# A change to a kernel

A Trainium2 kernel in raw Bass. Each change is traced through the code before it is run; then its result is given, and at the end why.

## The inputs

From the reference program:

~~~python
kernel_name = 'mk_xattn_ffn_d1_seqx_r4_51124d'
_drawn_inputs = setup_inputs
def setup_inputs(seed: int=0):
    np.random.seed(seed)
    _w = jnp.asarray
    def _rec_inputs():
        import jax
        import jax.numpy as jnp
        _rk = jax.random.key(seed)
        x = 7.22e-05 + 1 * jax.random.normal(jax.random.fold_in(_rk, 1), (2, 1024, 256), jnp.float32)
        _lenS = 1024 - jax.random.randint(jax.random.fold_in(_rk, 7), (2,), 0, max(1, 1024 // 4) + 1, jnp.int32)
        _lenS2 = 77 - jax.random.randint(jax.random.fold_in(_rk, 8), (2,), 0, max(1, 77 // 4) + 1, jnp.int32)
        _ctx_1024P = jax.random.normal(jax.random.fold_in(_rk, 11), (2, 16, 256), jnp.float32)
        _ctx_1024c = jax.random.dirichlet(jax.random.fold_in(_rk, 511), 0.3 * jnp.ones((16,), jnp.float32), (2, 77))
        _ctx_1024t = jnp.einsum('bsk,bkd->bsd', _ctx_1024c, _ctx_1024P)
        _ctx_1024t = _ctx_1024t * jax.lax.rsqrt(jnp.mean(jnp.square(_ctx_1024t)) + 1e-12) * 0.953939
        ctx_1024 = 4.13588e-05 + 0.999923 * (_ctx_1024t + 0.3 * jax.random.normal(jax.random.fold_in(_rk, 611), (2, 77, 256), jnp.float32))
        return (x, ctx_1024)
    x, ctx_1024 = _rec_inputs()
    def _L0_xattn_setup():
        import jax, jax.numpy as jnp
        import numpy as np
        N_HEAD = 16
        key = jax.random.key(seed)
        ks = jax.random.split(key, 5)
        b, l, d = (4, 512, 256)
        dh = d // N_HEAD
        return {'q': jax.random.normal(ks[0], (b, l, d), dtype=jnp.float32), 'kv': jax.random.normal(ks[1], (b, l, d), dtype=jnp.float32), 'Wq': jax.random.normal(ks[2], (d, d), dtype=jnp.float32) * 0.02, 'Wkv': jax.random.normal(ks[3], (2 * dh, d), dtype=jnp.float32) * 0.02, 'Wc': jax.random.normal(ks[4], (d, d), dtype=jnp.float32) * 0.02}
    _L0_xattn_all = _L0_xattn_setup()
    _L0_xattn_in = {k: v for k, v in _L0_xattn_all.items() if k in ('Wq', 'Wkv', 'Wc')}
    del _L0_xattn_all
    def _L0_ffn_setup():
        import jax, jax.numpy as jnp
        import numpy as np
        HIDDEN = 256
        INTER = 512
        NUM_EXPERTS = 8
        TOPK = 2
        STD = 0.02
        key = jax.random.key(seed)
        k1, k2, k3, k4 = jax.random.split(key, 4)
        return {'hidden_states': jax.random.normal(k1, (1, 512, HIDDEN), dtype=jnp.float32), 'w1': jax.random.normal(k2, (NUM_EXPERTS, 2 * INTER, HIDDEN), dtype=jnp.float32) * STD, 'w2': jax.random.normal(k3, (NUM_EXPERTS, HIDDEN, INTER), dtype=jnp.float32) * STD, 'router_w': jax.random.normal(k4, (NUM_EXPERTS, HIDDEN), dtype=jnp.float32) * STD}
    _L0_ffn_all = _L0_ffn_setup()
    _L0_ffn_in = {k: v for k, v in _L0_ffn_all.items() if k in ('w1', 'w2', 'router_w')}
    del _L0_ffn_all
    return {'x': x, 'ctx_1024': ctx_1024, 'L0_xattn_Wq': _L0_xattn_in['Wq'], 'L0_xattn_Wkv': _L0_xattn_in['Wkv'], 'L0_xattn_Wc': _L0_xattn_in['Wc'], 'L0_ffn_w1': _L0_ffn_in['w1'], 'L0_ffn_w2': _L0_ffn_in['w2'], 'L0_ffn_router_w': _L0_ffn_in['router_w']}
def setup_inputs(seed=0):
    import zlib
    import numpy as np
    out = dict(_drawn_inputs(seed))
    spreads = {}
    factors = {'L0_xattn_Wq': 8.0, 'L0_ffn_w1': 8.0, 'L0_ffn_w2': 8.0, 'L0_ffn_router_w': 8.0}
    for name, (base, spread) in spreads.items():
        noise = np.random.default_rng([zlib.crc32(name.encode()), seed]).standard_normal(out[name].shape)
        drawn = base * np.exp(spread * noise) if base else spread * noise
        out[name] = jnp.asarray(drawn.astype(out[name].dtype))
    for name, factor in factors.items():
        out[name] = (out[name] * factor).astype(out[name].dtype)
    return out
~~~

## The kernel

This version passes the check below. Parts that the changes do not touch are left out, as marked.

~~~python
from contextlib import ExitStack
import concourse.bass as bass
from concourse import mybir
F32 = mybir.dt.float32
F32R = mybir.dt.float32r
F16 = mybir.dt.float16
BF16 = mybir.dt.bfloat16
I32 = mybir.dt.int32
U32 = mybir.dt.uint32
ALU = mybir.AluOpType
ACT = mybir.ActivationFunctionType
AX = mybir.AxisListType
ds = bass.ds
P = 128
D = 256
DC = D // P
B = 2
S = 1024
T = B * S // P
HT = 4
QW = HT * P
NH = T // HT
NK = 77
H = 16
DH = D // H
SX = NK + 8
RW = D + 8
E = 8
FI = 512
FC = FI // P
BLK = 2 * S * B // P + E - 1
GR = 4
LAST = (BLK - 1) // GR
# ... lines 34 to 40 left out
EPS = 1e-5
assert DH ** -0.5 == SCALE and NC % LR == 0 and T * E == P
# ... lines 43 to 53 stand in the diff
def build(nc, x, ctxT, Wq, WqT, WkvT, Wc, WcT, routerT, w, out):
    rows = nc.dram_tensor("rows", [(T + 1) * P, RW], F32).ap()
    lows = nc.dram_tensor("lows", [NC, P, CW], BF16).ap()
    with ExitStack() as ctx:
        def sb(name, shape, dt=F32):
            return ctx.enter_context(nc.sbuf_tensor(name, shape, dt))
        def sem(name):
            return ctx.enter_context(nc.semaphore(name))
        ps = ctx.enter_context(nc.psum_tensor("ps", [P, 8, 512], F32))
# ... lines 63 to 70 stand in the diff
        k128 = sb("k128", [P, T])
        desc = sb("desc", [P, NK])
        half = sb("half", [P, HT])
        cum = sb("cum", [P, E, E])
        lt8 = sb("lt8", [P, E, E])
# ... lines 76 to 82 stand in the diff
        WC = sb("WC", [P, DC, RW])
        GT = sb("GT", [P, DC, B, SX])
        WKV = sb("WKV", [P, DC, 2 * DH])
        RT = sb("RT", [P, DC, E])
        kT = sb("kT", [P, B, NK])
        vv = sb("vv", [NK, B, DH])
        kb = sb("kb", [P, B, 2, HT, NK], F32R)
        vc = sb("vc", [NK, B, 32])
        cc = sb("cc", [NK, B])
        f0 = sb("f0", [P, 1])
        k0 = sb("k0", [P, 1])
        st = sb("st", [P, T, 6])
        mv = sb("mv", [P, T, 2])
        ve = sb("ve", [P, T])
        rs = sb("rs", [P, T])
        sd = sb("sd", [P, T])
        ng = sb("ng", [P, T])
        nm = sb("nm", [P, T])
        xn = sb("xn", [P, HT, D])
        m8 = sb("m8", [P, HT, 8])
        i8 = sb("i8", [P, HT, 8], U32)
        i8f = sb("i8f", [P, HT])
        oh = sb("oh", [P, T, NK], BF16)
        x0 = sb("x0", [P, T, E])
        mx = sb("mx", [P, HT, P])
        mT = sb("mT", [P, QW], F32R)
        pT = sb("pT", [P, 8, QW])
        uT = sb("uT", [P, 2, QW])
        rden = sb("rden", [P, HT, 4])
        oT = sb("oT", [P, HT, DC, P])
        g2 = sb("g2", [P, HT, E])
# ... lines 114 to 119 stand in the diff
        j8 = sb("j8", [P, HT, 8], U32)
        ef = sb("ef", [P, 2, HT])
        o12 = sb("o12", [P, 2, HT, E])
        pr = sb("pr", [P, 2, HT, E])
        cnt = sb("cnt", [P, HT, E], BF16)
        csum = sb("csum", [P, E])
        runs = sb("runs", [P, NH + 1, E], BF16)
# ... lines 127 to 130 left out
        sloti = sb("sloti", [P, 2 * HT], I32)
        bki = sb("bki", [P, 2 * HT], I32)
        rmi = sb("rmi", [P, 2 * HT], I32)
        rmf = sb("rmf", [P, 2 * HT])
        colf = sb("colf", [P, 2 * HT])
        tab = sb("tab", [P, P], F16)
        nb = sb("nb", [P, E])
        end = sb("end", [P, E])
        pickb = sb("pickb", [P, BLK], F16)
        eb = sb("eb", [P, BLK], I32)
        idx = sb("idx", [P, BLK], U32)
# ... lines 142 to 147 left out
        W1lo = sb("W1lo", [P, E * WC1, CW], BF16)
        qh, ql = qhl[:, :, 0], qhl[:, :, 1]
        pT1 = pT[:].rearrange("p n q -> p (n q)")
        xT = pT1[:, 2 * QW:2 * QW + 2 * DC * QW].rearrange("p (a c q) -> p a c q", a=2, c=DC)
        on = xn
        ones_f = mx[:, 0, :]
        WKR = oT[:, 0]
        oT1 = oT[:].rearrange("p t c q -> p (t c q)")
        pk, un, kp, k1 = (oT1[:, DC * P + n * NK:DC * P + (n + 1) * NK] for n in range(4))
        oh1 = oh[:].rearrange("p t n -> p (t n)")
        bval = oh1[:, 0:2 * HT * P].bitcast(F16).rearrange("p (n q) -> p n q", q=P)
        xyb = oh1[:, 0:D + FI]
        asel = WQT[:].rearrange("p c d -> p (c d)").bitcast(F16).rearrange("p (n q) -> p n q", q=P)
        ebc, ebn = (pT1[:, n * BLK * E:(n + 1) * BLK * E].rearrange("p (b e) -> p b e", e=E) for n in range(2))
        ebf, first, colb, tokp, idf = (pT1[:, 2 * BLK * E + n * BLK:2 * BLK * E + (n + 1) * BLK] for n in range(5))
        ce = pT1[:, 2 * BLK * E + 5 * BLK:2 * BLK * E + 5 * BLK + E * T].rearrange("p (e t) -> p e t", t=T)
# ... lines 164 to 166 left out
        CT = pT1[:, DC * D:DC * (D + B * NK)].rearrange("p (c n) -> p c n", c=DC)
        xg = xr
        x_hi, x_lo = kb1[:, 0:D], kb1[:, D:2 * D]
        y_hi, y_lo = mT[:], kb1[:, 2 * D:2 * D + FI]
        x_b = xyb[:, 0:D]
        y_b = xyb[:, D:D + FI]
        W2lo = X[:].rearrange("p t d -> p (t d)").bitcast(BF16).rearrange("p (n w) -> p n w", w=CW)
# ... lines 174 to 188 left out
        consts = sem("consts")
# ... lines 190 to 214 left out
        ql_ok = sem("ql_ok")
        cnt_mm = sem("cnt_mm")
        mask = sem("mask")
        kb_ok = sem("kb_ok")
        l1_mm = sem("l1_mm")
        mx_ok = sem("mx_ok")
        mx_rep = sem("mx_rep")
        mx_tr = sem("mx_tr")
        mT_ok = sem("mT_ok")
        l2_mm = sem("l2_mm")
        ex_ok = sem("ex_ok")
# ... lines 226 to 233 left out
        x2_ok = sem("x2_ok")
        g2_ok = sem("g2_ok")
        st2_ok = sem("st2_ok")
# ... lines 237 to 242 stand in the diff
        exr_ok = sem("exr_ok")
        rows_ok = sem("rows_ok")
        rows_out = sem("rows_out")
# ... lines 246 to 251 left out
        sl_ok = sem("sl_ok")
        hot_ok = sem("hot_ok")
        tab_mm = sem("tab_mm")
        tab_ok = sem("tab_ok")
        tot_mm = sem("tot_mm")
        rt_l = sem("rt_l")
        pickb_ok = sem("pickb_ok")
        idx_mm = sem("idx_mm")
# ... lines 260 to 278 left out
        def _(sp):
            for u in range(NH):
                sp.dma_start(X[:, u * HT:(u + 1) * HT, :], x[u * QW:(u + 1) * QW, :].rearrange("(t p) d -> p t d", p=P)
                             ).then_inc(x_in[u], 16)
                if u == 1:
                    sp.dma_start(WCN[:, :, 0:D], Wc.rearrange("(c p) n -> p c n", p=P)).then_inc(wc_in, 16)
                    sp.dma_start(WQT[:], WqT.rearrange("(c p) n -> p c n", p=P)).then_inc(wqt_in, 16)
            sp.dma_start(WC[:, :, 0:D], WcT.rearrange("(c p) n -> p c n", p=P)).then_inc(wc_in, 16)
            for e in range(E):
                sp.dma_start(raw[:, 2 + e * EC:2 + (e + 1) * EC, :], w[e * EC:(e + 1) * EC].rearrange("n p w -> p n w")
                             ).then_inc(raw_in[e], 16)
            sp.wait_ge(pad_ok, 1)
            sp.dma_start(rows[T * P:(T + 1) * P, :], xr[:, 0, :]).then_inc(rows_out, 16)
            sp.dma_start(out[T * P:(T + 1) * P, :], xr[:, 0, 0:D]).then_inc(rows_out, 16)
            def keep_lows(start, stop):
                for n in range(start, stop):
                    sp.wait_ge(low_ok, n + 1)
                    sp.dma_start(lows[n], low[:, n % LR, :]).then_inc(low_out[n % LR], 16)
            def keep_residual(v):
                sp.wait_ge(x2_ok, (v + 1) * HT)
                sp.dma_start(out[v * QW:(v + 1) * QW, :].rearrange("(t p) d -> p t d", p=P),
# ... lines 300 to 305 stand in the diff
                for j in range(LR):
                    sp.wait_ge(low_out[j], 16 * ((e + 1) * EC // LR))
            def inner_lows(v):
                sp.wait_ge(l2_mm, (v + 1) * STEPS)
                for e in range(2 * v, 2 * v + 2):
                    stored(e)
                    sp.dma_start(W1lo[:, e * WC1:(e + 1) * WC1, :],
                                 lows[e * EC:e * EC + WC1].rearrange("n p w -> p n w")).then_inc(low_in, 16)
            def outer_lows(v):
                sp.wait_ge(x2_out, 16 * (v + 1))
                sp.wait_ge(xn2_ok, (v + 1) * HT)
                for e in range(2 * v, 2 * v + 2):
                    stored(e)
                    sp.dma_start(W2lo[:, e * WC2:(e + 1) * WC2, :],
                                 lows[e * EC + WC1:(e + 1) * EC].rearrange("n p w -> p n w")).then_inc(low_in, 16)
            kept = 0
            for v in range(NH - 1):
                at = high_before(v + 1, SLOTS - 1)
# ... lines 324 to 330 stand in the diff
            keep_lows(kept, NC)
# ... lines 332 to 336 left out
        def _(pool):
            def iota(t, pattern, mult=0, start=0):
                pool.iota(t, pattern=pattern, base=start, channel_multiplier=mult,
# ... lines 340 to 346 stand in the diff
            iota(tok_f[:], [[P, T]], 1, 1)
            iota(k128[:], [[P, T]])
            iota(desc[:], [[-1, NK]], 0, NK)
            iota(cum[:], [[1, E], [-1, E]])
            iota(spare[:], [[0, 1]], 1, T * P + 1)
            pool.wait_ge(iotas, 11)
            for u in range(NH):
# ... lines 354 to 357 left out
                pool.tensor_tensor(nm[:, here], ng[:, here], rs[:, here], ALU.mult).then_inc(nm_ok, 1)
            def splits(start, stop):
                for n in range(start, stop):
# ... lines 361 to 363 left out
                    pool.tensor_tensor(low[:, n % LR, :], raw[:, n + 2, :], W[:, n, :].bitcast(F32), ALU.subtract
                                       ).then_inc(low_ok, 1)
            done = 0
            for v in range(NH):
                until = high_before(v + 1, SLOTS - 1)
                splits(done, until)
# ... lines 370 to 375 stand in the diff
            pool.wait_ge(x2_out, 16 * NH)
            def at_rows(b):
                return bass.IndirectOffsetOnAxis(ap=idx[:, b:b + 1], axis=0)
            for b in range(BLK + GR):
                if b >= GR:
# ... lines 381 to 384 left out
                    pool.indirect_dma_start(out=out, out_offset=at_rows(c), in_=ob[:, c % GR, :], in_offset=None,
                                            compute_op=ALU.add).then_inc(sc_out, 16)
                if b < BLK:
                    pool.indirect_dma_start(out=xg[:, b % GR, :], out_offset=None, in_=rows, in_offset=at_rows(b)
                                            ).then_inc(g_in[b % GR], 16)
            pool.wait_ge(sc_out, 16 * BLK)
        @block.scalar
        def _(act):
# ... lines 393 to 411 left out
            act.copy(vv[:], ps[0:NK, 1, 160:160 + B * DH].rearrange("p (b n) -> p b n", b=B)).then_inc(kv_out, 1)
# ... lines 413 to 431 left out
            def maxima_turned(u):
                act.wait_ge(mx_tr, u + 1)
                act.copy(mT[:], ps[:, 5, :]).then_inc(mT_ok, 1)
            def exps(u, s):
# ... lines 436 to 439 left out
                act.activation(pT[0:NK, 4 * (n % 2):4 * (n % 2) + 4, :], ps[0:NK, 0:4, :], ACT.Exp).then_inc(ex_ok, 1)
# ... lines 441 to 471 left out
            turns(3)
# ... lines 473 to 493 stand in the diff
                act.wait_ge(xh_ok, b + 1)
                act.copy(x_b, x_hi.bitcast(F32)).then_inc(xb_ok, 1)
            def result(b, j, first):
# ... lines 497 to 500 left out
                act.activation(ob[:, j, :], ps[:, 4, 0:D], ACT.Copy, scale=xg[:, j, ds(e + D, 1)]).then_inc(ob_ok, 1)
            def step(i, first, last):
                for j in range(GR if not last else BLK - i * GR):
# ... lines 504 to 506 left out
                    if not (last and b == BLK - 1):
# ... lines 508 to 518 left out
            result(BLK - 1, (BLK - 1) % GR, False)
        @block.vector
        def _(dve):
            dve.wait_ge(iotas, 5)
            dve.tensor_scalar(ident[:], iota_f[:], iota_p[:, 0:1], None, ALU.is_equal).then_inc(consts, 1)
            dve.memset(ones_f, 1.0).then_inc(consts, 1)
            dve.memset(ones[:], 1.0).then_inc(consts, 1)
            dve.tensor_scalar(tri[:], iota_f[:], iota_p[:, 0:1], None, ALU.is_gt).then_inc(consts, 1)
# ... lines 527 to 533 stand in the diff
                dve.wait_ge(x_in[u], 16)
                for t in range(u * HT, (u + 1) * HT):
                    dve.bn_stats(st[:, t, :], X[:, t, :]).then_inc(ln_st, 1)
# ... lines 537 to 540 left out
                dve.tensor_scalar(ng[:, here], mv[:, here, 0], -1.0, None, ALU.mult).then_inc(ln_v, 1)
                dve.tensor_scalar(ve[:, here], mv[:, here, 1], EPS, None, ALU.add).then_inc(ln_v, 1)
            def picks(u):
# ... lines 544 to 546 left out
                dve.tensor_tensor(sd[:, here], ve[:, here], rs[:, here], ALU.mult).then_inc(sd_ok, 1)
                dve.wait_ge(sc_mm, u + 1)
                for i in range(HT):
                    dve.max(m8[:, i, :], sc[:, i, 0:NK]).then_inc(pick, 1)
                for i in range(HT):
                    dve.wait_ge(pick, 9 * u + i + 1)
                    dve.max_index(i8[:, i, :], m8[:, i, :], sc[:, i, 0:NK]).then_inc(pick, 1)
                dve.wait_ge(sd_ok, u + 1)
                dve.wait_ge(pick, 9 * u + 8)
                dve.tensor_tensor(x0[:, here, :], sc[:, :, NK:SX], sd[:, here].unsqueeze(2).broadcast_to([P, HT, E]),
                                  ALU.mult).then_inc(sc_used, 1)
# ... lines 558 to 571 left out
            def picked(b):
                dve.wait_ge(cnt_mm, b + 1)
                dve.tensor_copy(cc[:, b:b + 1], ps[0:NK, COUNTS[b], 400:401]).then_inc(kb_ok, 1)
                chain(dve.tensor_scalar(pk, ps[:, COUNTS[b], 320:320 + NK], 0.5, None, ALU.is_ge))
                chain(dve.tensor_tensor(k1, pk, desc[:], ALU.mult))
                chain(dve.tensor_reduce(f0[:], k1, AX.X, ALU.max))
            def replaced(b):
                dve.wait_ge(kv_out, 2)
                chain(dve.scalar_tensor_tensor(k1, k1, f0[:, 0:1], kT[:, b, :], ALU.is_equal, ALU.mult))
                chain(dve.tensor_reduce(k0[:], k1, AX.X, ALU.add))
                chain(dve.tensor_scalar(un, pk, -1.0, 1.0, ALU.mult, ALU.add))
                chain(dve.tensor_tensor(k1, pk, kT[:, b, :], ALU.mult))
                chain(dve.scalar_tensor_tensor(kp, un, k0[:, 0:1], k1, ALU.mult, ALU.add))
            def spread(b):
                dve.tensor_tensor(kb[:, b, 0], kp.unsqueeze(1).broadcast_to([P, HT, NK]),
                                  slot4[:].unsqueeze(2).broadcast_to([P, HT, NK]), ALU.mult).then_inc(kb_ok, 1)
                dve.tensor_scalar(vc[:, b, 0:DH], vv[:, b, :], cc[:, b:b + 1], None, ALU.mult).then_inc(kb_ok, 1)
                dve.tensor_copy(vc[:, b, DH:DH + 1], cc[:, b:b + 1]).then_inc(kb_ok, 1)
                dve.wait_ge(kb_ok, KB * b + 2)
                for h in range(HT):
                    dve.scalar_tensor_tensor(kb[:, b, 1, h, :], kp, slot4[:, h:h + 1], kb[:, b, 0, h, :].bitcast(F32),
                                             ALU.mult, ALU.subtract).then_inc(kb_ok, 1)
# ... lines 594 to 608 stand in the diff
                dve.wait_ge(tu_mm, n + 1)
# ... lines 610 to 614 left out
                dve.tensor_tensor(on[:].rearrange("p t (j r o w) -> p t j r o w", j=2, r=4, o=2)[:, :, j, :, o, :],
                                  uv[:, :, :, 0:DH], rden[:].unsqueeze(3).broadcast_to([P, HT, 4, DH]), ALU.mult
                                  ).then_inc(on_ok, 1)
# ... lines 618 to 623 stand in the diff
                dve.bn_stats(st2[:, i, :], X[:, q, :]).then_inc(st2_ok, 1)
                dve.wait_ge(g2_ok, q + 1)
                dve.max(v8[:, i, :], g2[:, i, :]).then_inc(top, 1)
                dve.wait_ge(st2_ok, q + 1)
                dve.bn_aggr(mv2[:, i, :], st2[:, i, :]).then_inc(mv2_ok, 1)
                dve.wait_ge(top, TOPS * v + 2 * i + 1)
                dve.max_index(j8[:, i, :], v8[:, i, :], g2[:, i, :]).then_inc(top, 1)
# ... lines 631 to 636 stand in the diff
                dve.wait_ge(top, TOPS * v + 2 * HT + 1)
                dve.tensor_tensor(o12[:].rearrange("p k t e -> p (k t) e"),
                                  iota_f[:, 0:E].unsqueeze(1).broadcast_to([P, 2 * HT, E]),
                                  ef[:].rearrange("p k t -> p (k t)").unsqueeze(2).broadcast_to([P, 2 * HT, E]),
                                  ALU.is_equal).then_inc(top, 1)
# ... lines 642 to 644 left out
                dve.tensor_tensor(cnt[:], o12[:, 0], o12[:, 1], ALU.add).then_inc(cnt_s, 1)
                dve.wait_ge(cnt_s, v + 1)
                dve.tensor_reduce(csum[:], cnt[:].rearrange("p t e -> p e t"), AX.X, ALU.add).then_inc(run_ok, 1)
                dve.wait_ge(run_ok, 2 * v + 1)
                dve.tensor_tensor(runs[:, v + 1, :], runs[:, v, :], csum[:], ALU.add).then_inc(run_ok, 1)
# ... lines 650 to 659 stand in the diff
            def weighed(v):
                wide = lambda a: a.unsqueeze(2).broadcast_to([P, HT, E])
                dve.wait_ge(exr_ok, v + 1)
                dve.tensor_reduce(sme[:], ex[:], AX.X, ALU.add).then_inc(weigh, 1)
                dve.wait_ge(weigh, 4 * v + 2)
# ... lines 665 to 670 stand in the diff
                done = [LINKS * v]
                def link(ins):
                    done[0] += 1
# ... lines 674 to 680 stand in the diff
                link(dve.tensor_reduce(slot[:], pr[:].rearrange("p k t e -> p (k t) e"), AX.X, ALU.add))
                link(dve.tensor_copy(sloti[:], slot[:]))
                link(dve.tensor_scalar(rmi[:], sloti[:], P - 1, None, ALU.bitwise_and))
                link(dve.tensor_scalar(bki[:], sloti[:], 7, None, ALU.logical_shift_right))
                if v:
                    dve.wait_ge(tab_mm, v)
# ... lines 687 to 693 stand in the diff
                    dve.tensor_scalar(asel[:, n, :], iota_h[:], rmf[:, n:n + 1], None, ALU.is_equal).then_inc(hot_ok, 1)
# ... lines 695 to 704 stand in the diff
                            WKV[:, :, 0:DH].unsqueeze(2).broadcast_to([P, DC, P // DH, DH])).then_inc(kv_rep, 1)
# ... lines 706 to 708 left out
            dve.scalar_tensor_tensor(RT[:], ps[:, 2, 0:E].unsqueeze(1).broadcast_to([P, DC, E]), -1.0 / D, RT[:],
                                     ALU.mult, ALU.add).then_inc(rt_ok, 1)
            dve.wait_ge(rt_ok, 1)
            for b in range(B):
                dve.tensor_copy(GT[:, :, b, NK:SX], RT[:]).then_inc(gx_ok, 1)
            moments(2)
            moments(3)
            dve.memset(mx[:], 0.0).then_inc(consts, 1)
            dve.memset(vc[:], 0.0).then_inc(consts, 1)
            dve.memset(runs[:], 0.0).then_inc(consts, 1)
            dve.wait_ge(iotas, 11)
            dve.tensor_scalar(lt8[:], cum[:], 0.0, None, ALU.is_ge).then_inc(consts, 1)
            dve.memset(xr[:], 0.0).then_inc(pad_ok, 1)
            dve.wait_ge(consts, 12)
            def q_lows(u):
                q_low(u, 0)
                q_low(u, 1)
            picks(0)
            picks(1)
            q_lows(0)
            picked(0)
            replaced(0)
# ... lines 731 to 734 left out
            maxima(0, 0)
            maxima(0, 1)
            picks(3)
            maxima(0, 2)
            q_low(3, 0)
            maxima(0, 3)
# ... lines 741 to 759 stand in the diff
                    if u >= 1 and k == 7:
# ... lines 761 to 777 stand in the diff
            def link(ins):
                links[0] += 1
# ... lines 780 to 786 stand in the diff
            link(dve.tensor_reduce(end[:], cum[:], AX.X, ALU.add))
            link(dve.tensor_tensor(ebc, blk_f[:].unsqueeze(2).broadcast_to([P, BLK, E]),
                                   end[:].unsqueeze(1).broadcast_to([P, BLK, E]), ALU.is_ge))
            link(dve.tensor_reduce(ebf, ebc, AX.X, ALU.add))
            dve.tensor_scalar(eb[:], ebf, float(E - 1), None, ALU.min).then_inc(eb_ok, 1)
            link(dve.tensor_tensor(ebn, ebc, nb[:].unsqueeze(1).broadcast_to([P, BLK, E]), ALU.mult))
            link(dve.tensor_reduce(first, ebn, AX.X, ALU.add))
            link(dve.tensor_tensor(first, blk_f[:], first, ALU.subtract))
# ... lines 795 to 801 stand in the diff
                dve.wait_ge(xh_ok, b + 1)
                dve.tensor_tensor(x_lo, ps[:, 2, 0:D], x_hi.bitcast(F32), ALU.subtract).then_inc(xl_ok, 1)
            def step(i, blocks, last):
                for j in range(blocks):
                    b = i * GR + j
                    dve.wait_ge(sg_ok, b + 1)
                    dve.tensor_tensor(yb, sg, ps[:, 1, :], ALU.mult).then_inc(y_ok, 1)
# ... lines 809 to 811 left out
                    dve.tensor_tensor(y_lo, ps[:, 3, :], y_hi.bitcast(F32), ALU.subtract).then_inc(yl_ok, 1)
# ... lines 813 to 816 left out
            step(LAST, BLK - LAST * GR, True)
        @block.tensor
        def _(pe):
# ... lines 820 to 835 left out
            pe.wait_ge(consts, 8)
# ... lines 837 to 875 left out
            def counts(b):
                pe.wait_ge(oh_ok, (b + 1) * T // B)
                if b:
                    pe.wait_ge(mT_ok, 1)
                for t in range(b * T // B, (b + 1) * T // B):
                    pe.matmul(ps[:, COUNTS[b], 320:320 + NK], ones[:], oh[:, t, :], start=(t % (T // B) == 0),
                              stop=(t % (T // B) == T // B - 1))
                for t in range(b * T // B, (b + 1) * T // B):
# ... lines 884 to 889 stand in the diff
                    pe.wait_ge(kb_ok, KB * (u // 2 + 1))
# ... lines 891 to 896 stand in the diff
                        mm = pe.matmul(ps[:, 6 + r, 0:HT * NK], part[half_, u, j, t * P:(t + 1) * P],
                                       kb[half_, u // 2, hl].rearrange("p h n -> p (h n)"), start=(n == 0), stop=(n == 2))
                mm.then_inc(l1_mm, 1)
            def turn_maxima(u):
                pe.wait_ge(mx_rep, u + 1)
                if u == 0:
                    pe.wait_ge(ql_ok, 2 * NH)
                if u == 1:
                    pe.wait_ge(kb_ok, KB + 1)
                    pe.wait_ge(mask, CHAIN + 1)
# ... lines 907 to 914 stand in the diff
            def scores_turned(u, s):
                n = u * STEPS + s
                j, o = divmod(s, 2)
                if s == 0:
                    pe.wait_ge(mT_ok, u + 1)
# ... lines 920 to 924 left out
                for m, (part, hl) in enumerate(((qh, 0), (ql, 0), (qh, 1), (None, 0))):
                    for r in range(4):
                        quad = slice(r * 32, (r + 1) * 32)
                        if part is not None:
# ... lines 929 to 935 stand in the diff
                n = u * STEPS + s
# ... lines 937 to 941 left out
                for r in range(4):
                    mm = pe.matmul(ps[r * 32:(r + 1) * 32, 4, :], vc[:, u // 2, :], pT[0:NK, 4 * (n % 2) + r, :],
                                   start=True, stop=True)
                mm.then_inc(pv_mm, 1)
            def turn_sums(u, s):
                n = u * STEPS + s
                pe.wait_ge(ut_ok, n + 1)
                for i in range(HT):
                    mm = pe.transpose(ps[:, 4, i * P:(i + 1) * P], uT[:, n % 2, i * P:(i + 1) * P], ident[:])
                mm.then_inc(tu_mm, 1)
# ... lines 952 to 961 stand in the diff
                    for c in range(DC):
                        mm = pe.transpose(ps[:, 5, ((i % 2) * DC + c) * P:((i % 2) * DC + c + 1) * P],
                                          on[:, i, c * P:(c + 1) * P], ident[:])
                mm.then_inc(o_tr, 1)
            def combine(v, i):
# ... lines 967 to 970 left out
                if i:
                    pe.wait_ge(x2_ok, v * HT + i)
                    pe.wait_ge(g2_ok, v * HT + i)
# ... lines 974 to 976 left out
            def ranks(v):
# ... lines 978 to 1004 stand in the diff
                turn_x(u, 0)
# ... lines 1006 to 1027 left out
            logits(0, 0)
            score(3, (0, 1))
            logits(0, 1)
            score(3, (2, 3))
            logits(0, 2)
            project(3, 0)
            logits(0, 3)
# ... lines 1035 to 1047 stand in the diff
                        turn_heads(u - 1, k - 1)
                    if u < NH and k % 2 == 0 and k:
# ... lines 1050 to 1074 stand in the diff
            pe.wait_ge(idx_ok, 1)
            def turn_rows(j, value):
                pe.wait_ge(g_in[j], value)
                for c in range(DC):
                    mm = pe.transpose(ps[:, 2, c * P:(c + 1) * P], xg[:, j, c * P:(c + 1) * P], ident[:])
# ... lines 1080 to 1138 left out
            pe.wait_ge(ob_ok, BLK - 1)
# ... lines 1140 to 1167 left out
~~~

## The check

Each version is built for the chip and then run in the instruction-level simulator with its race detector on. The run must end, and the outputs must be finite and agree with the reference within bounds. A version can fail by a data race, a semaphore race, a deadlock, NaN or inf, wrong values, a read of memory that it has not written, or a refusal by the build. The simulator fills memory that was never written with NaN and refuses most reads of bytes that still belong to an earlier tile. The race detector takes semaphore waits and drains, with what follows from them, as order. Queue order serves between TensorE's matmuls and transposes, except in the row-tile case below; on another engine it does not order a compute instruction's write after an earlier compute instruction's read, whatever the distance. It also counts as data races, when nothing orders them, two engines on one PSUM bank and 32-partition quadrant, reads included; two matmuls from different row tiles of one tiling mode into one bank and quadrant; and two Pool instructions in which different Q7 cores both read or both write the same 16 partitions, the cores being counted from each operand's start partition. A wait on an engine's compute instruction covers its earlier compute instructions. Most reads of SBUF or PSUM bytes last written under another tensor's name are refused, padding included.

## Change 1, to the kernel above

~~~diff
--- before.py
+++ after.py
@@ -43,11 +43,15 @@
 STEPS = 4
 SLOTS = 2 * STEPS
 COUNTS = (6, 5)
+LEAD = 2
 KB = 8
 CHAIN = 8
 HIGH_HEAD = (0, 0, 2, 0)
-HIGH_SLOT = (2, 1, 2, 1, 2, 1, 2, 1)
+HIGH_SLOT = (2, 2, 2, 1, 2, 1, 1, 1)
 HIGH_FIRST = sum(HIGH_HEAD)
+def ahead(u, k):
+    w, n = divmod(SLOTS * (u + 1) + k + LEAD, SLOTS)
+    return (w, n) if w < NH else None
 def high_before(u, k):
     n = HIGH_FIRST + u * sum(HIGH_SLOT) + sum(HIGH_SLOT[:k])
     return min(NC, n)
@@ -63,8 +67,8 @@
         iota_f = sb("iota_f", [P, P])
         iota_p = sb("iota_p", [P, 1])
         iota_h = sb("iota_h", [P, P], F16)
-        iota_i = sb("iota_i", [P, H], I32)
-        row_i = sb("row_i", [P, H], I32)
+        iota_i = sb("iota_i", [P, 2 * H], I32)
+        row_i = sb("row_i", [P, 2 * H], I32)
         blk_f = sb("blk_f", [P, BLK])
         tok_f = sb("tok_f", [P, T])
         spare = sb("spare", [P, 1])
@@ -76,7 +80,7 @@
         ident = sb("ident", [P, P])
         tri = sb("tri", [P, P], BF16)
         ones = sb("ones", [P, P], BF16)
-        sel = sb("sel", [P, H], F32R)
+        sel = sb("sel", [P, 2 * H], F32R)
         slot4 = sb("slot4", [P, HT])
         X = sb("X", [P, T, D])
         WQT = sb("WQT", [P, DC, D])
@@ -114,6 +118,7 @@
         st2 = sb("st2", [P, HT, 6])
         mv2 = sb("mv2", [P, HT, 2])
         rs2 = sb("rs2", [P, HT])
+        nm2 = sb("nm2", [P, HT])
         xr = sb("xr", [P, HT, RW])
         xn2 = xr[:, :, 0:D]
         v8 = sb("v8", [P, HT, 8])
@@ -237,6 +242,8 @@
         mv2_ok = sem("mv2_ok")
         v2_ok = sem("v2_ok")
         rs2_ok = sem("rs2_ok")
+        ng2_ok = sem("ng2_ok")
+        nm2_ok = sem("nm2_ok")
         xn2_ok = sem("xn2_ok")
         weigh = sem("weigh")
         lm_ok = sem("lm_ok")
@@ -300,6 +307,7 @@
                              X[:, v * HT:(v + 1) * HT, :]).then_inc(x2_out, 16)
             def keep_rows(v):
                 sp.wait_ge(rows_ok, v + 1)
+                sp.wait_ge(xn2_ok, (v + 1) * HT)
                 sp.dma_start(rows[v * QW:(v + 1) * QW, :].rearrange("(t p) d -> p t d", p=P), xr[:]
                              ).then_inc(rows_out, 16)
             def stored(e):
@@ -324,7 +332,7 @@
                 keep_lows(kept, at)
                 keep_residual(v)
                 inner_lows(v)
-                kept = high_before(v + 2, 2)
+                kept = high_before(v + 2, SLOTS - 1)
                 keep_lows(at, kept)
                 keep_rows(v)
                 outer_lows(v)
@@ -340,7 +348,7 @@
                           allow_small_or_imprecise_dtypes=True).then_inc(iotas, 1)
             iota(iota_f[:], [[1, P]])
             iota(iota_p[:], [[0, 1]], 1)
-            iota(iota_i[:], [[0, H]], 1)
+            iota(iota_i[:], [[0, 2 * H]], 1)
             iota(iota_h[:], [[1, P]])
             pool.memset(half[:], -0.5).then_inc(iotas, 1)
             iota(blk_f[:], [[1, BLK]])
@@ -370,6 +378,10 @@
                 done = until
                 pool.wait_ge(v2_ok, v + 1)
                 pool.tensor_tensor(rs2[:], rs2[:], half[:], ALU.pow).then_inc(rs2_ok, 1)
+                pool.tensor_scalar(nm2[:], mv2[:, :, 0], -1.0, None, ALU.mult).then_inc(ng2_ok, 1)
+                pool.wait_ge(rs2_ok, v + 1)
+                pool.wait_ge(ng2_ok, v + 1)
+                pool.tensor_tensor(nm2[:], nm2[:], rs2[:], ALU.mult).then_inc(nm2_ok, 1)
             splits(done, NC)
             pool.wait_ge(idx_ok, 1)
             pool.wait_ge(rows_out, 16 * (NH + 2))
@@ -473,21 +485,31 @@
             high(HIGH_HEAD[3])
             q_highs(3)
             maxima_turned(0)
+            def x2_normal(v, tiles):
+                act.wait_ge(nm2_ok, v + 1)
+                act.wait_ge(rows_out, 32 + 16 * v)
+                for i in tiles:
+                    act.activation(xn2[:, i, :], X[:, v * HT + i, :], ACT.Identity, bias=nm2[:, i:i + 1],
+                                   scale=rs2[:, i:i + 1]).then_inc(xn2_ok, 1)
             for u in range(NH + 1):
                 for k in range(SLOTS):
                     if u < NH and k % 2 == 0:
                         exps(u, k // 2)
+                    if u + 1 < NH and k == 7:
+                        maxima_turned(u + 1)
                     if u < NH and k % 2 == 1:
                         sums_out(u, k // 2)
                     if u >= 1 and k in (1, 2):
                         heads_turned(u - 1, k - 1)
-                    if u >= 2 and k == 1:
+                    if u >= 2 and k == 3:
                         weights(u - 2)
+                        x2_normal(u - 2, (0, 1))
+                    if u >= 2 and k == 5:
+                        x2_normal(u - 2, (2, 3))
                     if u < NH:
                         high(HIGH_SLOT[k])
-                if u + 1 < NH:
-                    maxima_turned(u + 1)
             weights(NH - 1)
+            x2_normal(NH - 1, range(HT))
             def rows_in(b):
                 act.wait_ge(gx_tr, b + 1)
                 act.copy(x_hi, ps[:, 2, 0:D]).then_inc(xh_ok, 1)
@@ -527,7 +549,7 @@
             dve.tensor_scalar(row_i[:], iota_i[:], 31, None, ALU.bitwise_and).then_inc(consts, 1)
             dve.tensor_scalar(iota_i[:], iota_i[:], 4, 3, ALU.logical_shift_right, ALU.bitwise_and).then_inc(consts, 1)
             dve.wait_ge(consts, 6)
-            dve.tensor_tensor(sel[:], row_i[:], iota_f[:, 0:H], ALU.is_equal).then_inc(consts, 1)
+            dve.tensor_tensor(sel[:], row_i[:], iota_f[:, 0:2 * H], ALU.is_equal).then_inc(consts, 1)
             dve.tensor_tensor(slot4[:], iota_i[:, 0:HT], iota_f[:, 0:HT], ALU.is_equal).then_inc(consts, 1)
             def moments(u):
                 here = slice(u * HT, (u + 1) * HT)
@@ -594,15 +616,16 @@
             def maxima(u, k):
                 t, j = divmod(k, 2)
                 dve.wait_ge(l1_mm, u * SLOTS + k + 1)
-                if u and k == 0:
-                    dve.wait_ge(mx_tr, u)
-                dve.tensor_reduce(mx[:, t, j * 8:j * 8 + 8].rearrange("p (r h) -> p r h", r=2),
+                if u >= 2 and k == 0:
+                    dve.wait_ge(mx_tr, u - 1)
+                col = u % 2 * H
+                dve.tensor_reduce(mx[:, t, col + j * 8:col + j * 8 + 8].rearrange("p (r h) -> p r h", r=2),
                                   ps[:, 6:8, 0:HT * NK].rearrange("p r (h n) -> p r h n", n=NK),
                                   AX.X, ALU.max, negate=True).then_inc(mx_ok, 1)
                 if k == SLOTS - 1:
                     dve.wait_ge(mx_ok, (u + 1) * SLOTS)
-                    dve.tensor_copy(mx[:].rearrange("p t (r h) -> p t r h", r=4)[:, :, 1:4, 0:H],
-                                    mx[:, :, 0:H].unsqueeze(2).broadcast_to([P, HT, 3, H])).then_inc(mx_rep, 1)
+                    dve.tensor_copy(mx[:].rearrange("p t (r h) -> p t r h", r=4)[:, :, 1:4, col:col + H],
+                                    mx[:, :, col:col + H].unsqueeze(2).broadcast_to([P, HT, 3, H])).then_inc(mx_rep, 1)
             def normalise(u, s):
                 n = u * STEPS + s
                 j, o = divmod(s, 2)
@@ -618,6 +641,8 @@
             def residual(v, i):
                 q = v * HT + i
                 dve.wait_ge(wc_mm, q + 1)
+                if v and i == 0:
+                    dve.wait_ge(nm2_ok, v)
                 dve.tensor_tensor(X[:, q, :], X[:, q, :], ps[:, 5, 0:D], ALU.add).then_inc(x2_ok, 1)
                 dve.tensor_tensor(g2[:, i, :], ps[:, 5, D:RW], x0[:, q, :], ALU.add).then_inc(g2_ok, 1)
                 dve.wait_ge(x2_ok, q + 1)
@@ -631,6 +656,8 @@
             TOPS = 2 * HT + 2
             def choose(v):
                 dve.wait_ge(mv2_ok, (v + 1) * HT)
+                if v:
+                    dve.wait_ge(xn2_ok, v * HT)
                 dve.tensor_scalar(rs2[:], mv2[:, :, 1], EPS, None, ALU.add).then_inc(v2_ok, 1)
                 dve.wait_ge(top, TOPS * v + 2 * HT)
                 dve.tensor_copy(ef[:], j8[:, :, 0:2].rearrange("p t k -> p k t")).then_inc(top, 1)
@@ -650,10 +677,6 @@
             def scaled(v):
                 wide = lambda a: a.unsqueeze(2).broadcast_to([P, HT, E])
                 dve.wait_ge(rs2_ok, v + 1)
-                dve.wait_ge(rows_out, 32 + 16 * v)
-                for i in range(HT):
-                    dve.tensor_scalar(xn2[:, i, :], X[:, v * HT + i, :],
-                                      mv2[:, i, 0:1], rs2[:, i:i + 1], ALU.subtract, ALU.mult).then_inc(xn2_ok, 1)
                 dve.tensor_tensor(lm[:], g2[:], v8[:, :, 0:1].broadcast_to([P, HT, E]), ALU.subtract).then_inc(weigh, 1)
                 dve.wait_ge(weigh, 4 * v + 1)
                 dve.tensor_tensor(lm[:], lm[:], wide(rs2[:]), ALU.mult).then_inc(lm_ok, 1)
@@ -665,6 +688,7 @@
                 dve.reciprocal(sme[:], sme[:]).then_inc(weigh, 1)
                 dve.tensor_tensor(ex[:], ex[:], cnt[:], ALU.mult).then_inc(weigh, 1)
                 dve.wait_ge(weigh, 4 * v + 4)
+                dve.wait_ge(rows_out, 32 + 16 * v)
                 dve.tensor_tensor(xr[:, :, D:RW], ex[:], wide(sme[:]), ALU.mult).then_inc(rows_ok, 1)
             LINKS = 6
             def places(v):
@@ -674,7 +698,7 @@
                     ins.then_inc(rt_l, 1)
                     dve.wait_ge(rt_l, done[0])
                 dve.wait_ge(pre_mm, v + 1)
-                rank = ps[:, 5, 320:320 + HT * E].rearrange("p (t e) -> p t e", e=E)
+                rank = ps[:, 6, 320:320 + HT * E].rearrange("p (t e) -> p t e", e=E)
                 for k in range(2):
                     dve.tensor_tensor(pr[:, k], o12[:, k], rank, ALU.mult).then_inc(sl_ok, 1)
                 dve.wait_ge(sl_ok, 2 * v + 2)
@@ -687,7 +711,8 @@
                 link(dve.tensor_copy(rmf[:], rmi[:]))
                 link(dve.scalar_tensor_tensor(colf[:], ef[:].rearrange("p k t -> p (k t)"), float(T), bki[:],
                                               ALU.mult, ALU.add))
-                for n in range(2 * HT):
+            def hots(v, start, stop):
+                for n in range(start, stop):
                     i = n % HT
                     dve.tensor_scalar(bval[:, n, :], iota_h[:], colf[:, n:n + 1], tok_f[:, v * HT + i:v * HT + i + 1],
                                       ALU.is_equal, ALU.mult).then_inc(hot_ok, 1)
@@ -695,10 +720,10 @@
             def table(v):
                 dve.wait_ge(tab_mm, v + 1)
                 if v == 0:
-                    dve.tensor_copy(tab[:], ps[:, 5, 320:320 + P]).then_inc(tab_ok, 1)
+                    dve.tensor_copy(tab[:], ps[:, 7, 320:320 + P]).then_inc(tab_ok, 1)
                 else:
                     dve.wait_ge(tab_ok, v)
-                    dve.tensor_tensor(tab[:], ps[:, 5, 320:320 + P], tab[:], ALU.add).then_inc(tab_ok, 1)
+                    dve.tensor_tensor(tab[:], ps[:, 7, 320:320 + P], tab[:], ALU.add).then_inc(tab_ok, 1)
             moments(0)
             dve.wait_ge(kv_in, 16)
             dve.tensor_copy(WKR.rearrange("p c (s w) -> p c s w", w=DH),
@@ -741,19 +766,21 @@
             q_low(3, 1)
             for k in range(4, SLOTS):
                 maxima(0, k)
+            for k in range(LEAD):
+                maxima(1, k)
             for u in range(NH + 1):
                 for k in range(SLOTS):
-                    if u + 1 < NH:
-                        maxima(u + 1, k)
+                    if ahead(u, k):
+                        maxima(*ahead(u, k))
                     if u >= 1 and k == 0:
                         normalise(u - 1, STEPS - 1)
                     if u < NH and k % 2 == 0 and k:
                         normalise(u, k // 2 - 1)
+                    if u == 0 and k == 2:
+                        picked(1)
                     if u == 0 and k == 3:
-                        picked(1)
+                        replaced(1)
                     if u == 0 and k == 4:
-                        replaced(1)
-                    if u == 0 and k == 5:
                         spread(1)
                     if u >= 1 and 3 <= k <= 6:
                         residual(u - 1, k - 3)
@@ -761,17 +788,22 @@
                         choose(u - 1)
                     if u >= 2:
                         v = u - 2
-                        if k == 0:
+                        if k == 1:
                             places(v)
-                        if k == 1:
+                        if k == 2:
                             scaled(v)
-                        if k == 2:
+                            hots(v, 0, 2)
+                        if k == 3:
+                            hots(v, 2, 4)
+                        if k == 5:
                             weighed(v)
+                            hots(v, 4, 8)
                         if k == 7:
                             table(v)
             v = NH - 1
             places(v)
             scaled(v)
+            hots(v, 0, 8)
             table(v)
             weighed(v)
             links = [LINKS * NH]
@@ -780,7 +812,7 @@
                 ins.then_inc(rt_l, 1)
                 dve.wait_ge(rt_l, links[0])
             dve.wait_ge(tot_mm, 1)
-            link(dve.tensor_tensor(ce, ps[:, 6, 360:360 + E].unsqueeze(2).broadcast_to([P, E, T]),
+            link(dve.tensor_tensor(ce, ps[:, 5, 360:360 + E].unsqueeze(2).broadcast_to([P, E, T]),
                                    k128[:].unsqueeze(1).broadcast_to([P, E, T]), ALU.is_gt))
             link(dve.tensor_reduce(nb[:], ce, AX.X, ALU.add))
             link(dve.tensor_tensor(cum[:], lt8[:], nb[:].unsqueeze(1).broadcast_to([P, E, E]), ALU.mult))
@@ -795,7 +827,7 @@
             link(dve.scalar_tensor_tensor(colb, ebf, float(T), first, ALU.mult, ALU.add))
             dve.tensor_scalar(pickb[:], colb, iota_p[:, 0:1], None, ALU.is_equal).then_inc(pickb_ok, 1)
             dve.wait_ge(idx_mm, 1)
-            link(dve.tensor_copy(tokp, ps[:, 7, 400:400 + BLK]))
+            link(dve.tensor_copy(tokp, ps[:, 4, 400:400 + BLK]))
             link(dve.tensor_scalar(idf, tokp, 0.0, spare[:, 0:1], ALU.is_equal, ALU.mult))
             dve.scalar_tensor_tensor(idx[:], tokp, -1.0, idf, ALU.add, ALU.add).then_inc(idx_ok, 1)
             def rows_low(b):
@@ -884,6 +916,7 @@
                     mm = pe.matmul(ps[0:NK, COUNTS[b], 400:401], oh[:, t, :], ones[:, 0:1], start=(t % (T // B) == 0),
                                    stop=(t % (T // B) == T // B - 1))
                 mm.then_inc(cnt_mm, 1)
+            ranked, placed = [0], [0]
             def logits(u, k):
                 t, j = divmod(k, 2)
                 if u % 2 == 0 and k == 0:
@@ -891,6 +924,10 @@
                 pe.wait_ge(ql_ok, 2 * u + j + 1)
                 if u or k:
                     pe.wait_ge(mx_ok, u * SLOTS + k)
+                if ranked[0]:
+                    pe.wait_ge(sl_ok, 2 * ranked[0])
+                if placed[0]:
+                    pe.wait_ge(tab_ok, placed[0])
                 for n, (part, hl) in enumerate(((qh, 0), (ql, 0), (qh, 1))):
                     for r in range(2):
                         half_ = slice(r * 64, (r + 1) * 64)
@@ -907,8 +944,6 @@
                 if u >= 2:
                     pe.wait_ge(g2_ok, (u - 1) * HT)
                     pe.wait_ge(x2_ok, (u - 1) * HT)
-                if u >= 3:
-                    pe.wait_ge(tab_ok, u - 2)
                 for i in range(HT):
                     mm = pe.transpose(ps[:, 5, i * P:(i + 1) * P], mx[:, i, :], ident[:])
                 mm.then_inc(mx_tr, 1)
@@ -929,7 +964,7 @@
                             keys, rhs = kb[quad, u // 2, hl, (2 * r + o) % 4, :], part[quad, u, j, :]
                         else:
                             h = j * 8 + 2 * r + o
-                            keys, rhs = sel[quad, h:h + 1].broadcast_to([32, NK]), mT[quad, :]
+                            keys, rhs = sel[quad, u % 2 * H + h:u % 2 * H + h + 1].broadcast_to([32, NK]), mT[quad, :]
                         mm = pe.matmul(ps[0:NK, r, :], keys, rhs, start=(m == 0), stop=(m == 3))
                 mm.then_inc(l2_mm, 1)
             def sums(u, s):
@@ -952,10 +987,11 @@
             def turn_heads(v, g):
                 pe.wait_ge(on_ok, (v + 1) * STEPS)
                 if g == 0:
-                    if v:
-                        pe.wait_ge(sl_ok, 2 * v)
+                    if v + 1 < NH:
+                        pe.wait_ge(mT_ok, v + 2)
                     else:
-                        pe.wait_ge(mT_ok, 2)
+                        pe.wait_ge(x2_ok, v * HT)
+                        pe.wait_ge(g2_ok, v * HT)
                 else:
                     pe.wait_ge(oT_ok, 2 * v + 1)
                 for i in range(2 * g, 2 * g + 2):
@@ -978,27 +1014,32 @@
                 pe.wait_ge(cnt_s, v + 1)
                 if v:
                     pe.wait_ge(run_ok, 2 * v)
-                if v + 2 < NH:
-                    pe.wait_ge(mT_ok, v + 3)
+                if ahead(v + 2, 0):
+                    w, n = ahead(v + 2, 0)
+                    pe.wait_ge(mx_ok, SLOTS * w + n + 1)
                 else:
-                    pe.wait_ge(tab_ok, v)
-                pe.matmul(ps[:, 5, 320:320 + HT * E], tri[:], cnt[:].rearrange("p t e -> p (t e)"), start=True, stop=False)
-                pe.matmul(ps[:, 5, 320:320 + HT * E].rearrange("p (t e) -> p t e", e=E), ones[:],
+                    pe.wait_ge(mx_ok, SLOTS * NH)
+                ranked[0] = v + 1
+                pe.matmul(ps[:, 6, 320:320 + HT * E], tri[:], cnt[:].rearrange("p t e -> p (t e)"), start=True, stop=False)
+                pe.matmul(ps[:, 6, 320:320 + HT * E].rearrange("p (t e) -> p t e", e=E), ones[:],
                           runs[:, v, :].unsqueeze(1).broadcast_to([P, HT, E]), start=False, stop=False)
                 for i in range(HT - 1):
-                    mm = pe.matmul(ps[:, 5, 320 + (i + 1) * E:320 + HT * E].rearrange("p (t e) -> p t e", e=E), ones[:],
+                    mm = pe.matmul(ps[:, 6, 320 + (i + 1) * E:320 + HT * E].rearrange("p (t e) -> p t e", e=E), ones[:],
                                    cnt[:, i, :].unsqueeze(1).broadcast_to([P, HT - 1 - i, E]),
                                    start=False, stop=(i == HT - 2))
                 mm.then_inc(pre_mm, 1)
             def place(v):
                 pe.wait_ge(hot_ok, 4 * HT * (v + 1))
-                if v + 1 < NH:
-                    pe.wait_ge(x2_ok, (v + 2) * HT)
-                    pe.wait_ge(g2_ok, (v + 2) * HT)
+                if ahead(v + 2, SLOTS - 2):
+                    w, n = ahead(v + 2, SLOTS - 2)
+                    pe.wait_ge(mx_ok, SLOTS * w + n + 1)
                 else:
-                    pe.wait_ge(sl_ok, 2 * NH)
+                    pe.wait_ge(mx_ok, SLOTS * NH)
+                if v:
+                    pe.wait_ge(tab_ok, v)
+                placed[0] = v + 1
                 for n in range(2 * HT):
-                    mm = pe.matmul(ps[:, 5, 320:320 + P], bval[:, n, :], asel[:, n, :], start=(n == 0),
+                    mm = pe.matmul(ps[:, 7, 320:320 + P], bval[:, n, :], asel[:, n, :], start=(n == 0),
                                    stop=(n == 2 * HT - 1))
                 mm.then_inc(tab_mm, 1)
             def turns(u):
@@ -1035,13 +1076,21 @@
             project(3, 1)
             for k in range(4, SLOTS):
                 logits(0, k)
+            logits(1, 0)
             turn_maxima(0)
+            logits(1, 1)
             for u in range(NH + 1):
                 for k in range(SLOTS):
+                    if u + 1 < NH and k == 7:
+                        turn_maxima(u + 1)
                     if u < NH and k % 2 == 0:
                         scores_turned(u, k // 2)
-                    if u + 1 < NH:
-                        logits(u + 1, k)
+                    if u >= 2 and k == 1:
+                        ranks(u - 2)
+                    if u >= 2 and k == 7:
+                        place(u - 2)
+                    if ahead(u, k):
+                        logits(*ahead(u, k))
                     if u < NH and k % 2 == 1:
                         sums(u, k // 2)
                     if u >= 1 and k in (1, 2):
@@ -1050,25 +1099,20 @@
                         turn_sums(u, k // 2 - 1)
                     if u >= 1 and k == 0:
                         turn_sums(u - 1, STEPS - 1)
-                    if u == 0 and k == 2:
+                    if u == 0 and k == 1:
                         counts(1)
                     if u >= 1 and 3 <= k <= 6:
                         combine(u - 1, k - 3)
-                    if u >= 2 and k == 0:
-                        ranks(u - 2)
-                    if u >= 2 and k == 7:
-                        place(u - 2)
-                if u + 1 < NH:
-                    turn_maxima(u + 1)
             v = NH - 1
             ranks(v)
             pe.wait_ge(run_ok, 2 * NH)
-            pe.wait_ge(mx_ok, SLOTS * NH)
-            pe.matmul(ps[:, 6, 360:360 + E], ones[:], runs[:, NH, :], start=True, stop=True).then_inc(tot_mm, 1)
+            pe.wait_ge(x2_ok, T)
+            pe.wait_ge(g2_ok, T)
+            pe.matmul(ps[:, 5, 360:360 + E], ones[:], runs[:, NH, :], start=True, stop=True).then_inc(tot_mm, 1)
             place(v)
             pe.wait_ge(tab_ok, NH)
             pe.wait_ge(pickb_ok, 1)
-            pe.matmul(ps[:, 7, 400:400 + BLK], tab[:], pickb[:], start=True, stop=True).then_inc(idx_mm, 1)
+            pe.matmul(ps[:, 4, 400:400 + BLK], tab[:], pickb[:], start=True, stop=True).then_inc(idx_mm, 1)
             pe.wait_ge(hi_ok, NC)
             pe.wait_ge(low_in, 16 * 2 * E)
             pe.wait_ge(eb_ok, 1)
~~~

### Trace

1. Hunks in order.
   - Constants: `LEAD = 2`, a new `HIGH_SLOT`, and `ahead(u, k)`.
   - `iota_i`, `row_i` and `sel` widen to 2*H columns. New `nm2` buffer, new semaphores `ng2_ok` and `nm2_ok`.
   - SP: `keep_rows` also waits `xn2_ok`, and the `kept` bound changes.
   - Pool: wider iota, and `nm2` computed after `rs2`.
   - ACT: `x2_normal` writes `xn2`, `maxima_turned` moves to k == 7, `weights` moves to k == 3.
   - DVE: `sel` width; `maxima` alternates columns of `mx`; waits added in `residual` and `choose`; the xn2 work is removed; `rows_out` wait moved; rank bank 5→6; `hots` split out; table bank 5→7; slots rescheduled; totals bank 6→5; index bank 7→4.
   - PE: `ranked`/`placed` waits in `logits`; `tab_ok` wait dropped from `turn_maxima`; `sel` index by parity; `turn_heads`, `ranks` and `place` waits changed; loop order changed, logits run LEAD slots further ahead.

2. Constants. The old slots sum to 12; the new ones sum to 2+2+2+1+2+1+1+1 = 12. The first seven sum to 11 in both, so `high_before(v+1, 7)` is unchanged. `ahead(0,0)` = divmod(10,8) = (1,2). With `maxima(1,0)` and `maxima(1,1)` before the loop, indices continue without a gap. `ahead(2,5)` = divmod(31,8) = (3,7), and `ahead(2,6)` = (4,0), giving None. Coverage is complete.

3. `sel`. `row_i` = p & 31 is compared with `iota_f[:, 0:32]`, a one-hot over 32 rows. The transposed `mx` has row r*32 + col + h, and the selector is `u % 2 * H + h`. Values agree. `slot4` still reads `iota_i[:, 0:HT]`, every column of which holds p >> 4 & 3. Closed.

4. `nm2`. Pool writes -mean after `v2_ok`, which `choose` raises after `mv2_ok`. It then waits `rs2_ok` and `ng2_ok` and multiplies. ACT waits `nm2_ok`, so `rs2`, `nm2` and X are ordered. Does round v+1 overwrite them early? `choose(v)` waits `xn2_ok >= v*HT` before writing `rs2` and raising `v2_ok`, so Pool's next `nm2` write follows ACT's reads. `mv2` is rewritten by `bn_aggr` in `residual(v,0)`, which follows `dve.wait_ge(nm2_ok, v)`. Closed. Identity computes func(scale*in + bias) = (x - mean)*rs, which is right.

5. `xr`. ACT waits `rows_out` 32+16v, and DVE waits the same before `xr[:, :, D:RW]`. SP waits `rows_ok` and `xn2_ok`. `outer_lows` waits `xn2_ok` before overwriting X. Closed.

6. `mx`. The old `maxima(u, 0)` waited `mx_tr >= u`, meaning the transposes of round u-1 had finished. The new wait is `if u >= 2 and k == 0: dve.wait_ge(mx_tr, u - 1)`, one round looser, relying on column parity. PE reads
   `pe.transpose(ps[:, 5, i * P:(i + 1) * P], mx[:, i, :], ident[:])`,
   which is all 128 columns, both parities. Does anything order the odd-column writes after the even round's read?
   - PE before the loop: `logits(1, 0)`, then `turn_maxima(0)`, then `logits(1, 1)`.
   - `logits(1,0)` waits `mx_ok` 8 and raises `l1_mm` to 9.
   - DVE: `maxima(0, 7)` raises `mx_ok` to 8, and its copy raises `mx_rep` to 1. Then `maxima(1, 0)` waits `l1_mm >= 9` only. With u = 1 there is no `mx_tr` wait. Its col is 16, and it writes `mx[:, 0, 16:24]`.
   - `turn_maxima(0)` waits `mx_rep >= 1` and `ql_ok >= 2*NH`, then reads `mx[:, 0, 0:128]`.

7. Testing both directions of that pair. Read before write would need DVE to wait on a PE instruction at or after the transposes. `l1_mm` 9 comes from `logits(1,0)`, issued before them, so a wait on it does not cover them. Write before read would need PE to wait on a DVE increment at or after `maxima(1,0)`. `mx_rep` 1 precedes that instruction; `ql_ok` 2*NH is raised by the query lows, with `q_low(3, 1)` ahead of `maxima(0, 4)`. Neither direction is ordered. The bytes, columns 16:24 of tile 0, overlap on all 128 partitions. The values may survive, since the selector puts zero on the other parity, but it is a write against an unordered read. `maxima(1,1)` waits `l1_mm` 10 from `logits(1,1)`, after the transposes, so it is ordered.

8. Middle trip, u = 0. PE at k=6 issues `logits(2,0)`, and at k=7 `turn_maxima(1)`. DVE `maxima(2,0)` waits `l1_mm` 17 and `mx_tr >= 1`, which is the transpose of round 0. It writes `mx[:, 0, 0:8]` while `turn_maxima(1)` may read `mx[:, 0, :]`. Same race. Last trip, u = 1: `maxima(3,0)` waits `mx_tr >= 2`, and `turn_maxima(2)` is the third. Same again.

9. Banks 6/7 for ranks and the table. `ranks(0)` at PE (2,1) waits `mx_ok` for `ahead(2,0)` = (3,2), so 27. DVE `maxima(3,2)` is at (2,0), satisfiable. It then sets `ranked[0] = 1`. The following `logits(3,3)` in the same slot waits `sl_ok >= 2`. `sl_ok` rises in `places(0)`, at DVE (2,1), but there `maxima(*ahead(2,1))` = `maxima(3,3)` comes first and waits `l1_mm >= 28`, which `logits(3,3)` raises. Could another increment supply `sl_ok`? Only `places` raises `sl_ok`, and its first two increments are those of `places(0)`, so no. This is a cycle: PE waits on `places(0)`, and DVE waits on `logits(3,3)` ahead of it. If execution reaches u = 2, it hangs.

10. Table at k=7. `place(0)` at PE (2,7) waits `ahead(2,6)` = None, so `mx_ok >= 32`, met at (2,5). No logits remain after it, so `placed` binds nothing. Bank 5 for `turn_heads(v,0)` waits `mT_ok` v+2, from ACT (v,7), before PE (v+1,1). Closed. For v = 3 the waits are 12 on `x2_ok` and `g2_ok`. Closed. The totals in bank 5 wait `x2_ok` and `g2_ok` at T. Closed.

11. `counts(1)` at PE (0,1) waits `mT_ok` 1; `picked(1)` reads at DVE (0,2); `turn_maxima(1)` waits `kb_ok` KB+1 and `mask` CHAIN+1. `spread(1)` at (0,4) precedes `logits(2,0)` at (0,6). Closed.

12. Weighing. Two faults stand on every schedule. The `mx` race is met before the main loop, at `maxima(1,0)` against `turn_maxima(0)`. The PE/DVE cycle lies at u = 2, k = 1, far later. The race detector should therefore meet the unordered pair first; if a hang were reported ahead of races, it would be the deadlock. The forecast is a data race on `mx`.

Verdict before the run: it fails with a data race (chance of passing: 2 in 100).

### Result

The version failed with a data race.

~~~text
RaceCondition: Single-core race (core 0)
WRITE(mx) without proper synchronization with prior op READ(mx) which is PE instruction #167, but this WRITE is only synchronized with PE instructions through #166.
Prior Instruction I-2580 :  PE Matmult wait:S[ql_ok]>=8 out=[dt.float32@ps_set+2560:[[4096, 128], [1, 128]]] in=[dt.float32@ident_set:[[128, 128], [1, 128]], dt.float32@mx_set:[[512, 128], [1, 128]]] start_tensor_calc=True stop_tensor_calc=True is_transpose=True tile_size=(128, 128) tile_position=(0, 0) 
Current Instruction I-1672 : DVE TensorReduce wait:S[l1_mm]>=9 out=[dt.float32@mx_set+16:[[512, 128], [1, 8]]] in=[dt.float32@ps_set+3072:[[4096, 128], [512, 2], [77, 4], [1, 77]]] op=AluOpType.max axis=AxisListType.X negate=True  update:S[mx_ok]++1
~~~

## Trying a fix

Steps 7 and 8 found it: `maxima(1, 0)` waits `l1_mm` 9, PE #166, while the transpose reading `mx` is #167. Repair needs `mx_tr >= u`; `x2_ok` then forces `maxima` behind `residual` at k 6. Step 9's cycle opens with `places` before `maxima` at k 1.

~~~diff
--- before.py
+++ after.py
@@ -617,6 +617,6 @@
                 t, j = divmod(k, 2)
                 dve.wait_ge(l1_mm, u * SLOTS + k + 1)
-                if u >= 2 and k == 0:
-                    dve.wait_ge(mx_tr, u - 1)
+                if u and k == 0:
+                    dve.wait_ge(mx_tr, u)
                 col = u % 2 * H
                 dve.tensor_reduce(mx[:, t, col + j * 8:col + j * 8 + 8].rearrange("p (r h) -> p r h", r=2),
@@ -771,6 +771,4 @@
             for u in range(NH + 1):
                 for k in range(SLOTS):
-                    if ahead(u, k):
-                        maxima(*ahead(u, k))
                     if u >= 1 and k == 0:
                         normalise(u - 1, STEPS - 1)
@@ -801,4 +799,6 @@
                         if k == 7:
                             table(v)
+                    if ahead(u, k):
+                        maxima(*ahead(u, k))
             v = NH - 1
             places(v)
~~~

Every first write of a round now follows the transposes of the round before. With `maxima` last in each slot, `residual` supplies `x2_ok` for `turn_maxima`, and `places` supplies `sl_ok` for `logits(3, 3)`, so both cycles open. The lead of two slots stays. The main risk is a further wait cycle or race in the moved normalisation, never reached so far; left-out waits in `combine` and `scores_turned` likely keep their slot order. Chance of passing: 77 in 100.

The patched version passed the check.

The run confirms that no race or deadlock remains in the simulator; the patched version was not run on a chip. The patch cures both faults, though neither change was tested alone. "Repair needs `mx_tr >= u`" is too strong: it holds only while the transposes read `mx[:, i, :]` whole and `logits` of the next round are issued before them. Reading one parity alone, with the row layout that `mT[quad, :]` expects kept, could also do, and so could transposes issued ahead of those `logits` (this last not run). The patch gives up the looser wait and makes the column parity idle. "The lead of two slots stays" holds for the slot numbers only: `maxima(u + 2, 0)` stands in slot 6 of trip u, but it now waits for `turn_maxima(u + 1)`, which PE issues in slot 7. By the printed waits, only k 1 and k 6 needed the move (not run). The forecast guessed at left-out waits.

## Why change 1 failed

The deciding rule, from the check, is that a write must be ordered after another engine's earlier read of the same bytes by semaphore waits and drains, with what follows from them. Before the change, `if u and k == 0: dve.wait_ge(mx_tr, u)` gave that order. Column parity separates the writes, but the read stayed full width.

The second fault has its own rule: two engines must not each wait for an increment that the other issues only after its own wait.

On a chip the raced columns reach only the other parity's rows of `mT`, which `sel` multiplies by zero. The buffer was zeroed first and the new maxima should be finite, so this pair is likely harmless to values (not run). The later cycle would hang a chip (not run).

The trace in hindsight. The forecast was right: steps 6 and 7 decided it, and both hold. The last case of step 8, "Same again", is false. `turn_maxima(2)` waits `g2_ok` and `x2_ok` at 4, which `residual(0, 3)` raises at DVE (1,6), after `maxima(3, 0)` in the same slot. That write is therefore ordered before the read and does not race; the u = 0 case of the step does. The result settles the doubt of step 12 about which fault is reported first. The cycle in step 9 was never run by itself. The patched version ran to its end, so it cannot contain that cycle; it issues `places(0)` before `maxima(3, 3)`. Step 11 leans partly on left-out lines for `mask`.

To carry over. When a buffer is split by parity so that a wait can be loosened by one round, check that every reader's access pattern is narrowed to its own parity too, not only the writers', or that another wait orders each full-width read against the writes of the other parity.
